# A change to a kernel

A Trainium2 kernel in raw Bass. Each change is traced through the code before it is run; then its result is given, and at the end why.

## The inputs

From the reference program:

~~~python
kernel_name = 'mk_adj_resnorm_d1_adj_r2_537992'
_drawn_inputs = setup_inputs
def setup_inputs(seed: int=0):
    np.random.seed(seed)
    _w = jnp.asarray
    def _rec_inputs():
        import jax
        import jax.numpy as jnp
        _gk = jax.random.key(seed)
        x = -0.0002422 + 1 * jax.random.normal(jax.random.fold_in(_gk, 1), (128, 128, 512), jnp.float32)
        _a = jax.random.bernoulli(jax.random.fold_in(_gk, 2), 0.125, (128, 128, 128))
        adj = _a.astype(jnp.int32)
        return (x, adj)
    x, adj = _rec_inputs()
    def _L0_gnn_setup():
        import jax, jax.numpy as jnp
        import numpy as np
        IN_DIM = 512
        OUT_DIM = 512
        BATCH = 128
        NUM_OBJS = 100
        key = jax.random.key(seed)
        k1, k2, k3, k4, k5 = jax.random.split(key, 5)
        stdv = 1.0 / np.sqrt(OUT_DIM)
        feature = jax.random.normal(k1, (BATCH, NUM_OBJS, IN_DIM), dtype=jnp.float32)
        graph = jax.random.randint(k2, (BATCH, NUM_OBJS, NUM_OBJS), 0, 2, dtype=jnp.int32)
        weight = jax.random.uniform(k3, (IN_DIM, OUT_DIM), dtype=jnp.float32, minval=-stdv, maxval=stdv)
        wq = jax.random.uniform(k4, (IN_DIM, OUT_DIM), dtype=jnp.float32, minval=-stdv, maxval=stdv)
        wk = jax.random.uniform(k5, (IN_DIM, OUT_DIM), dtype=jnp.float32, minval=-stdv, maxval=stdv)
        return {'feature': feature, 'graph': graph, 'weight': weight, 'wq': wq, 'wk': wk}
    _L0_gnn_all = _L0_gnn_setup()
    _L0_gnn_in = {k: v for k, v in _L0_gnn_all.items() if k in ('weight', 'wq', 'wk')}
    del _L0_gnn_all
    return {'x': x, 'adj': adj, 'L0_gnn_weight': _L0_gnn_in['weight'], 'L0_gnn_wq': _L0_gnn_in['wq'], 'L0_gnn_wk': _L0_gnn_in['wk']}
def setup_inputs(seed=0):
    import zlib
    import numpy as np
    out = dict(_drawn_inputs(seed))
    spreads = {}
    factors = {}
    for name, (base, spread) in spreads.items():
        noise = np.random.default_rng([zlib.crc32(name.encode()), seed]).standard_normal(out[name].shape)
        drawn = base * np.exp(spread * noise) if base else spread * noise
        out[name] = jnp.asarray(drawn.astype(out[name].dtype))
    for name, factor in factors.items():
        out[name] = (out[name] * factor).astype(out[name].dtype)
    return out
~~~

## The kernel

This version passes the check below. Parts that the changes do not touch are left out, as marked.

~~~python
from contextlib import ExitStack
import concourse.bass as bass
from concourse import mybir
F32 = mybir.dt.float32
F32R = mybir.dt.float32r
BF16 = mybir.dt.bfloat16
I32 = mybir.dt.int32
ALU = mybir.AluOpType
ACT = mybir.ActivationFunctionType
AX_X = mybir.AxisListType.X
P = 128
BANK = 512
HALF = 256
EPS = 1e-5
WARM_UP = 16
A11, A12, A22, S1, S2, S3, S4 = range(7)
# ... lines 17 to 19 left out
def graph_attention_layernorm(nc, xt, x, adjt, w, wqt, wkt, out):
    pairs = xt.shape[0]
    nodes, d = x.shape[1], x.shape[2]
    chunks = d // P
# ... lines 24 to 28 left out
    with ctx:
        def sb(name, shape, dt=F32, to=ctx):
            return to.enter_context(nc.sbuf_tensor(name, shape, dt))
        def sem(name):
            return ctx.enter_context(nc.semaphore(name))
        m_hi, m_lo = sb("m_hi", [P, 7, 2, HALF], F32R), sb("m_lo", [P, 7, 2, HALF], F32R)
        wy_hi, wy_lo = sb("wy_hi", [P, 4, 2, BANK], F32R), sb("wy_lo", [P, 4, 2, BANK], F32R)
        wr_hi, wr_lo = sb("wr_hi", [P, 3, 2, HALF], F32R), sb("wr_lo", [P, 3, 2, HALF], F32R)
        xo_hi0, xo_lo0 = sb("xo_hi0", [P, 7, 2, HALF], F32R), sb("xo_lo0", [P, 7, 2, HALF], F32R)
        raw = [sb(f"raw{s}", [P, 8, HALF]) for s in range(2)]
        yt = [sb(f"yt{j}", [P, 4, HALF]) for j in range(2)]
        zeros = sb("zeros", [P, BANK], BF16)
# ... lines 41 to 43 left out
        x_sum = [sb(f"x_sum{s}", [P, 2]) for s in range(2)]
        neg_mean = [sb(f"neg_mean{s}", [P, 2]) for s in range(2)]
# ... lines 46 to 49 left out
        with ExitStack() as setup:
# ... lines 51 to 54 left out
            wt = sb("wt", [P, 4, 2, HALF], F32, setup)
        m_raw = wqt_raw
        mt = wkt_raw[:, :, :].rearrange("p a (b c) -> p a b c", b=2)
        xo_hi = [xo_hi0, sb("xo_hi1", [P, 7, 2, HALF], F32R)]
# ... lines 59 to 68 left out
        expd = sb("expd", [P, 2, nodes])
        p_hi, p_lo = sb("p_hi", [P, 2, nodes], F32R), sb("p_lo", [P, 2, nodes], F32R)
# ... lines 71 to 77 stand in the diff
            return t[:, P:P + HALF] if s == 0 else t[:, 0:HALF]
        def alpha_cols(t, s):
            return t[:, 0:P] if s == 0 else t[:, HALF:HALF + P]
        def both_slots(t):
            return t.rearrange("p (a b) -> p a b", b=P)[:, ::3, :]
        def each_pair(t):
            return t.rearrange("p (a b) -> p a b", b=P)
        wqk_loaded = [sem(f"wqk_loaded{o}") for o in range(chunks)]
        w_loaded = sem("w_loaded")
        raw_loaded = [sem(f"raw_loaded{s}") for s in range(2)]
        adj_loaded = [sem(f"adj_loaded{s}") for s in range(2)]
        x_loaded = [sem(f"x_loaded{s}") for s in range(4)]
        stored = [sem(f"stored{s}") for s in range(4)]
# ... lines 91 to 114 stand in the diff
        @block.sync
        def _(sp):
            def load_raw(r, k):
                s = k % 2
                sp.dma_start(raw[s][:, 0:4, :], xt[r * 4 + k, :, :, :]).then_inc(raw_loaded[s], 16)
            def half(r, k):
                q = r * 4 + k
                if there(r, k + 2):
                    if there(r, k):
                        sp.wait_ge(kept_done, q + 1)
                    sp.dma_start(adj_in[k % 2][:, :, :], adjt[q + 2, :, :, :]).then_inc(adj_loaded[k % 2], 16)
                if there(r, k - 2):
                    sp.wait_ge(normalised, q - 1)
                    s = (k - 2) % 4
                    sp.dma_start(out_q[q - 2, :, :, :], x_in[s][:, :, :]).then_inc(stored[s], 16)
                if there(r, k + 1):
                    s = (k + 1) % 4
                    if there(r, k - 3):
# ... lines 133 to 154 stand in the diff
                half(0, k)
            with sp.Fori(1, rounds - 2) as r:
# ... lines 157 to 167 left out
        def _(pe):
            def product(to, left, right, opens):
                (l_hi, l_lo), (r_hi, r_lo) = left, right
                for c in range(2):
                    for n, (lt, rt) in enumerate([(l_hi, r_hi), (l_hi, r_lo), (l_lo, r_hi)]):
                        last = nc.tensor.matmul(to, lt[:, c, :], rt[:, c, :], start=opens and c == n == 0,
                                                stop=c == 1 and n == 2, skip_group_check=not opens)
                return last
            def y_product(k, j, s, to, opens=False):
                cols = slice(j * P, (j + 1) * P)
                return product(to[:, 0:HALF], (m_hi[:, k, :, cols], m_lo[:, k, :, cols]),
                               (xo_hi[s][:, k, :, :], xo_lo[s][:, k, :, :]), opens).then_inc(y_done, 1)
            def v_product(k, slot, s, to, opens=False):
                nodes_of = slice(slot * P, (slot + 1) * P)
                left = xo_hi[s][:, k, :, nodes_of], xo_lo[s][:, k, :, nodes_of]
                if k in (A11, A12, A22, S1):
                    cols = slice(slot * P, slot * P + HALF + P)
                    to, right = to[:, 0:HALF + P], (wy_hi[:, k, :, cols], wy_lo[:, k, :, cols])
                else:
                    to, right = v_cols(to, slot), (wr_hi[:, k - S2, :, :], wr_lo[:, k - S2, :, :])
                return product(to, left, right, opens).then_inc(v_done, 1)
            def half(r, k):
# ... lines 190 to 212 stand in the diff
                if has_v:
                    if after_v:
                        pe.wait_ge(v_c21, q)
                        pe.wait_ge(alpha_added, q)
# ... lines 217 to 236 stand in the diff
                if has_v:
                    pe.wait_ge(v_u2, q + 1)
# ... lines 239 to 256 stand in the diff
                    attend(r, k - 1)
                if has_v:
                    pe.wait_ge(v_u3, q + 1)
# ... lines 260 to 266 stand in the diff
                    pe.wait_ge(v_c22, q + 1)
# ... lines 268 to 276 stand in the diff
                q = r * 4 + k
                s = k % 2
# ... lines 279 to 281 left out
                if there(r, k - 1):
                    pe.wait_ge(residual_done, q * 2)
                for b in range(2):
                    cols = slice(b * d, (b + 1) * d)
                    terms = [(p_hi, v_hi[s]), (p_hi, v_lo[s]), (p_lo, v_hi[s])]
                    for n, (p, v) in enumerate(terms):
                        last = nc.tensor.matmul(attended[b], p[:, b, :], v[:, cols], start=n == 0, stop=n == 2)
# ... lines 289 to 295 stand in the diff
                    c = slice(i * P, (i + 1) * P)
                    terms = [(wq_hi, wk_hi), (wq_hi, wk_lo), (wq_lo, wk_hi)]
                    for n, (a, b) in enumerate(terms):
                        last = nc.tensor.matmul(m_bank[i], a[:, o, c], b[:, o, :], start=o == n == 0,
                                                stop=o == chunks - 1 and n == len(terms) - 1)
                    if o == chunks - 1:
                        last.then_inc(m_done, 1)
# ... lines 303 to 315 left out
        def _(act):
            def x_hi_a11(r, k):
                q, s, pp = r * 4 + k, k // 2 % 2, k % 2
                act.wait_ge(raw_loaded[pp], (r * 2 + k // 2 + 1) * 16)
# ... lines 320 to 351 stand in the diff
                act.wait_ge(y_done, u * EACH + NTH[A12])
                if j == 0:
                    nc.scalar.copy(wy_hi[:, 0, 0, 0:P], y_a[:, 0:P]).then_inc(y_c11_hi, 1)
                    nc.scalar.copy(yt[0][:, 0, P:HALF], y_a[:, P:HALF]).then_inc(y_c11_copied, 1)
                else:
                    nc.scalar.copy(both_slots(wy_hi[:, 0, 1, :]), each_pair(y_a[:, 0:HALF])).then_inc(y_c11_hi, 1)
# ... lines 358 to 364 stand in the diff
                if there(r, k - 1):
# ... lines 366 to 373 stand in the diff
            def y_hi_c12(r, k):
                u = r * 4 + k
                act.wait_ge(y_c12, u + 1)
                nc.scalar.copy(both_slots(wy_hi[:, 1, 1, :]), each_pair(yt[1][:, 1, :])).then_inc(y_hi_done, 1)
            def v_s1_copy(r, k):
                q, s = r * 4 + k, k % 2
                act.wait_ge(v_done, q * EACH + NTH[A11])
# ... lines 381 to 399 left out
            def exponent(r, k):
# ... lines 401 to 404 left out
                for b in range(2):
                    last = nc.scalar.activation(expd[:, b, :], masked[:, b, :], ACT.Exp, bias=neg_max[:, b:b + 1],
                                                accum_out=row_sum[:, b:b + 1])
                last.then_inc(exp_done, 1)
            def p_high(r, k):
# ... lines 410 to 413 left out
                for b in range(2):
                    last = nc.scalar.activation(p_hi[:, b, :], expd[:, b, :], ACT.Identity, scale=row_inv[:, b:b + 1])
# ... lines 416 to 421 stand in the diff
                                                accum_out=square_sum[t][:, b:b + 1])
                last.then_inc(squared, 1)
            def normalise(r, k):
                q, s, t = r * 4 + k, k % 4, k % 2
                act.wait_ge(offset_done, q + 1)
                for b in range(2):
                    last = nc.scalar.activation(x_in[s][:, b, :], x_in[s][:, b, :], ACT.Identity,
                                                bias=offset[t][:, b:b + 1], scale=rstd[t][:, b:b + 1])
# ... lines 430 to 437 stand in the diff
                    v_s1_copy(r, k)
                if j == 0 and there(r, k):
                    y_hi_c12(r, k + 1)
                if there(r, k + 2):
                    y_s1_copy(r, k + 2)
                if there(r, k + 4):
                    x_hi_a11(r, k + 4)
                if there(r, k - 1):
                    exponent(r, k - 1)
                if there(r, k):
                    copy_alpha(r, k)
                if there(r, k - 1):
                    p_high(r, k - 1)
                if j == 1 and there(r, k + 1):
                    y_hi_first_slot(r, k + 1)
                if there(r, k - 2):
                    square(r, k - 2)
                if there(r, k + 4):
                    x_hi_s123(r, k + 4)
                if there(r, k):
                    v_c11(r, k)
                if there(r, k + 2):
                    y_c11(r, k + 2)
                if there(r, k - 2):
                    normalise(r, k - 2)
                if there(r, k + 4):
# ... lines 464 to 509 stand in the diff
                for k in range(4):
# ... lines 511 to 518 left out
        def _(dve):
            def low(lo, whole, hi):
                return nc.vector.tensor_tensor(lo, whole, hi.bitcast(F32), ALU.subtract)
            def add(to, one, other):
                return nc.vector.tensor_tensor(to, one, other, ALU.add)
# ... lines 524 to 532 stand in the diff
                dve.wait_ge(y_done, u * EACH + NTH[S2])
                add(yt[j][:, 1, :], y_b[:, 0:HALF], yt[j][:, 3, :]).then_inc(y_u2, 1)
            def y_u3_c22(r, k):
                u, j = r * 4 + k, k % 2
                dve.wait_ge(y_done, u * EACH + NTH[S3])
                add(yt[j][:, 2, :], y_b[:, 0:HALF], yt[j][:, 3, :]).then_inc(y_u3, 1)
                dve.wait_ge(y_u3, u + 1)
                add(yt[j][:, 2, :], y_c[:, 0:HALF], yt[j][:, 2, :]).then_inc(y_c22, 1)
            def y_c11_low(r, k):
                u, j = r * 4 + k, k % 2
                dve.wait_ge(y_c11_hi, u + 1)
                if j == 0:
                    dve.wait_ge(y_c11_copied, r * 2 + k // 2 + 1)
                    low(wy_lo[:, 0, 0, 0:P], y_a[:, 0:P], wy_hi[:, 0, 0, 0:P]).then_inc(y_c11_lo, 1)
                else:
                    low(both_slots(wy_lo[:, 0, 1, :]), each_pair(y_a[:, 0:HALF]), both_slots(wy_hi[:, 0, 1, :])
                        ).then_inc(y_c11_lo, 1)
            def y_c21_add(r, k):
# ... lines 551 to 556 stand in the diff
                dve.wait_ge(y_u2, u + 1)
                add(yt[j][:, 1, :], y_c[:, 0:HALF], yt[j][:, 1, :]).then_inc(y_c12, 1)
            def v_u2_add(r, k):
                q, s = r * 4 + k, k % 2
                dve.wait_ge(v_s1, q + 1)
                dve.wait_ge(v_done, q * EACH + NTH[S2])
# ... lines 563 to 611 left out
            def p_low(r, k):
                q = r * 4 + k
                dve.wait_ge(p_hi_done, q + 1)
                for b in range(2):
                    last = nc.vector.scalar_tensor_tensor(out=p_lo[:, b, :], in0=expd[:, b, :], scalar=row_inv[:, b:b + 1],
                                                          in1=p_hi[:, b, :].bitcast(F32), op0=ALU.mult, op1=ALU.subtract)
                last.then_inc(p_lo_done, 1)
# ... lines 619 to 635 stand in the diff
                nc.vector.tensor_scalar(var_eps[t][:, :], square_sum[t][:, :], 1.0 / d, EPS, ALU.mult, ALU.add
                                        ).then_inc(var_done, 1)
            def half(r, k):
# ... lines 639 to 658 left out
                if there(r, k + 2):
                    y_u3_c22(r, k + 2)
# ... lines 661 to 663 left out
                if there(r, k + 2):
# ... lines 665 to 719 stand in the diff
                for k in range(4):
# ... lines 721 to 728 left out
        def _(pool):
# ... lines 730 to 754 stand in the diff
                low(wy_lo[:, 1:4, 0, 0:P], yt[0][:, 1:4, 0:P], wy_hi[:, 1:4, 0, 0:P]).then_inc(y_lo_done, 1)
            def y_lo_second_slot(r, k):
                u = r * 4 + k
# ... lines 758 to 769 stand in the diff
                low(both_slots(wy_lo[:, 1, 1, :]), each_pair(yt[1][:, 1, :]), both_slots(wy_hi[:, 1, 1, :])
                    ).then_inc(y_lo_done, 1)
# ... lines 772 to 780 left out
            def root(r, k):
# ... lines 782 to 787 left out
                nc.gpsimd.tensor_tensor(offset[t][:, :], neg_mean[t][:, :], rstd[t][:, :], ALU.mult).then_inc(offset_done, 1)
            def half(r, k):
# ... lines 790 to 802 stand in the diff
                    root(r, k - 2)
                if there(r, k + 4):
                    x_lo_part(r, k + 4, S1, S4, 2)
                if there(r, k + 5):
                    sums(r, k + 5)
                if j == 1 and there(r, k + 1):
                    y_lo_second_slot(r, k + 1)
                if there(r, k + 4):
                    x_lo_part(r, k + 4, S4, S4 + 1, 4)
# ... lines 812 to 816 left out
            nc.gpsimd.tensor_tensor(wt[:, 1, :, :], block_of(w_raw, 1, 2), block_of(w_raw, 1, 1), ALU.subtract
                                    ).then_inc(wt_done, 1)
            nc.gpsimd.tensor_tensor(wt[:, 3, :, :], block_of(w_raw, 2, 2), block_of(w_raw, 1, 2), ALU.subtract
                                    ).then_inc(wt_done, 1)
            pool.wait_ge(wt_done, 1)
            nc.gpsimd.tensor_tensor(wt[:, 2, :, :], block_of(w_raw, 2, 2), wt[:, 1, :, :], ALU.subtract
                                    ).then_inc(wt_done, 1)
# ... lines 824 to 838 stand in the diff
                for k in range(4):
# ... lines 840 to 846 left out
def kernel(x, adj, L0_gnn_weight, L0_gnn_wq, L0_gnn_wk):
# ... lines 848 to 852 left out
    pairs, chunks = batch // 2, d // P
# ... lines 854 to 873 left out
~~~

## The check

Each version is built for the chip and then run in the instruction-level simulator with its race detector on. The run must end, and the outputs must be finite and agree with the reference within bounds. A version can fail by a data race, a semaphore race, a deadlock, NaN or inf, wrong values, a read of memory that it has not written, or a refusal by the build. The simulator fills memory that was never written with NaN and refuses most reads of bytes that still belong to an earlier tile.

## Change 1, to the kernel above

~~~diff
--- before.py
+++ after.py
@@ -71,7 +71,7 @@
         bank = [ctx.enter_context(nc.psum_tensor(f"bank{i}", [P, BANK], F32))[:, :] for i in range(8)]
         v_a, v_b, v_c, y_a, y_b, y_c = bank[0:6]
         attended = bank[6:8]
-        m_bank = [bank[0], bank[1], bank[2], bank[6]]
+        m_bank = [bank[0], bank[1], bank[6], bank[7]]
         def block_of(t, h, g):
             return t[:, 2 * h - 2:2 * h, (g - 1) * HALF:g * HALF]
         def v_cols(t, s):
@@ -91,24 +91,29 @@
         m_done, y_done, v_done, attn_done = sem("m_done"), sem("y_done"), sem("v_done"), sem("attn_done")
         half_set, zeros_set = sem("half_set"), sem("zeros_set")
         wqk_hi_done, wqk_split = sem("wqk_hi_done"), sem("wqk_split")
-        m_copied, mt_done, m_hi_done, m_split = sem("m_copied"), sem("mt_done"), sem("m_hi_done"), sem("m_split")
-        wt_done, w_hi_done, w_split = sem("wt_done"), sem("w_hi_done"), sem("w_split")
-        x_hi_done = sem("x_hi_done")
+        m_copied, m_hi_done, m_split = sem("m_copied"), sem("m_hi_done"), sem("m_split")
+        mt_done = sem("mt_done")
+        wt_done, w_hi_done, wt_hi_done = sem("wt_done"), sem("w_hi_done"), sem("wt_hi_done")
+        w_split, wt_split = sem("w_split"), sem("wt_split")
+        x_hi_done = [sem(f"x_hi_done{s}") for s in range(2)]
         y_s1, y_c11_hi, y_c11_copied, y_hi_done = sem("y_s1"), sem("y_c11_hi"), sem("y_c11_copied"), sem("y_hi_done")
         v_s1, v_c11_hi, v_rest_hi, alpha_copied = sem("v_s1"), sem("v_c11_hi"), sem("v_rest_hi"), sem("alpha_copied")
         exp_done, p_hi_done, squared, normalised = sem("exp_done"), sem("p_hi_done"), sem("squared"), sem("normalised")
-        x_lo_a = sem("x_lo_a")
+        x_lo_a = [sem(f"x_lo_a{s}") for s in range(2)]
         y_u2, y_u3, y_c22, y_c21, y_c12, y_c11_lo = (
             sem("y_u2"), sem("y_u3"), sem("y_c22"), sem("y_c21"), sem("y_c12"), sem("y_c11_lo"))
         v_u2, v_u3, v_c22, v_c21, v_c12, v_c11_lo, v_rest_lo = (
             sem("v_u2"), sem("v_u3"), sem("v_c22"), sem("v_c21"), sem("v_c12"), sem("v_c11_lo"), sem("v_rest_lo"))
+        y_d_second, y_dc21_lo = sem("y_d_second"), sem("y_dc21_lo")
         alpha_added, masked_done, max_done, inv_done, p_lo_done = (
             sem("alpha_added"), sem("masked_done"), sem("max_done"), sem("inv_done"), sem("p_lo_done"))
         residual_done, mean_done, var_done = sem("residual_done"), sem("mean_done"), sem("var_done")
-        x_sums, x_lo_s = sem("x_sums"), sem("x_lo_s")
-        y_d, y_lo_done = sem("y_d"), sem("y_lo_done")
+        x_sums = [sem(f"x_sums{s}") for s in range(2)]
+        x_lo_s = [sem(f"x_lo_s{s}") for s in range(2)]
+        y_d_first, y_lo_done = sem("y_d_first"), sem("y_lo_done")
         kept_done, rstd_done, offset_done = sem("kept_done"), sem("rstd_done"), sem("offset_done")
-        M_PARTS, W_PARTS = 7, 5
+        M_PARTS, W_PARTS, WT_PARTS = 7, 3, 2
+        M_NTH = {k: n + 1 for n, k in enumerate((A11, S1, S2, A12, S3, S4, A22))}
         def there(r, k):
             return not isinstance(r, int) or 0 <= 4 * r + k < pairs
         block = ctx.enter_context(nc.Block())
@@ -133,22 +138,23 @@
                         sp.wait_ge(stored[s], (r + (k + 1) // 4) * 16)
                     sp.dma_start(x_in[s][:, :, :], x_q[q + 1, :, :, :]).then_inc(x_loaded[s], 16)
                 if there(r, k + 6):
-                    sp.wait_ge(x_lo_a, q * 2 + 10)
-                    sp.wait_ge(x_lo_s, q * 2 + 10)
+                    sp.wait_ge(x_lo_a[k % 2], (r * 2 + k // 2) * 2 + 6)
+                    sp.wait_ge(x_lo_s[k % 2], (r * 2 + k // 2) * 2 + 6)
                     load_raw(r, k + 6)
             for o in range(chunks):
                 sp.dma_start(wqt_raw[:, o, :], wqt[:, o, :]).then_inc(wqk_loaded[o], 16)
                 if o >= 2:
                     sp.dma_start(wkt_raw[:, o, :], wkt[:, o, :]).then_inc(wqk_loaded[o], 16)
-            load_raw(0, 0)
-            load_raw(0, 1)
+                if o in (1, 2):
+                    load_raw(0, o - 1)
             sp.dma_start(w_raw[:, :, :], w).then_inc(w_loaded, 16)
             for k in range(2):
-                sp.wait_ge(x_lo_a, k * 2 + 2)
-                sp.wait_ge(x_lo_s, k * 2 + 2)
+                sp.wait_ge(x_lo_a[k], 2)
+                sp.wait_ge(x_lo_s[k], 2)
                 load_raw(0, k + 2)
             sp.wait_ge(m_split, M_PARTS)
             sp.wait_ge(w_split, W_PARTS)
+            sp.wait_ge(wt_split, WT_PARTS)
             half(-1, 2)
             half(-1, 3)
             for k in range(4):
@@ -190,23 +196,26 @@
                 q = r * 4 + k
                 u = q + 2
                 slot, j = k % 2, k % 2
+                group = r * 2 + k // 2
+                next_group = group + 1
                 s, s_next = k // 2 % 2, (k // 2 + 1) % 2
                 has_v, has_y = there(r, k), there(r, k + 2)
                 after_v, after_y = there(r, k - 1), there(r, k + 1)
                 if has_v:
                     if not there(r, k - 1):
                         pe.wait_ge(w_split, W_PARTS)
+                        pe.wait_ge(wt_split, WT_PARTS)
                     pe.wait_ge(y_c11_lo, q - slot + 2)
                     if slot == 1:
-                        pe.wait_ge(y_lo_done, (q - 1) * 2 + 2)
+                        pe.wait_ge(y_lo_done, group * 3 + 2)
                     if after_v:
                         pe.wait_ge(v_c11_lo, q)
                     v_product(A11, slot, s, v_a, opens=True)
                 if has_y:
                     if j == 0:
-                        pe.wait_ge(x_lo_a, (u + 1) * 2 + 1)
+                        pe.wait_ge(x_lo_a[1], next_group * 2 + 1)
                     if not there(r, k + 1):
-                        pe.wait_ge(m_split, 1)
+                        pe.wait_ge(m_split, M_NTH[A11])
                     else:
                         pe.wait_ge(y_c11_lo, u)
                     y_product(A11, j, s_next, y_a, opens=True)
@@ -217,20 +226,22 @@
                     v_product(S2, slot, s, v_b, opens=True)
                 if has_y:
                     if j == 0:
-                        pe.wait_ge(x_lo_s, (u + 1) * 2 + 1)
+                        pe.wait_ge(x_lo_s[1], next_group * 2 + 1)
                     if not there(r, k + 1):
-                        pe.wait_ge(m_split, 2)
+                        pe.wait_ge(m_split, M_NTH[S2])
                     else:
                         pe.wait_ge(y_c21, u)
                     y_product(S2, j, s_next, y_b, opens=True)
                 if has_v:
                     if after_v:
                         pe.wait_ge(v_c12, q)
-                    pe.wait_ge(y_lo_done, (q - slot) * 2 + 3)
+                    if slot == 0:
+                        pe.wait_ge(y_lo_done, group * 3 + 1)
+                    pe.wait_ge(y_dc21_lo, group + 1)
                     v_product(S1, slot, s, v_c, opens=True)
                 if has_y:
                     if not there(r, k + 1):
-                        pe.wait_ge(m_split, 3)
+                        pe.wait_ge(m_split, M_NTH[S1])
                     else:
                         pe.wait_ge(y_c12, u)
                     y_product(S1, j, s_next, y_c, opens=True)
@@ -239,18 +250,18 @@
                     v_product(S3, slot, s, v_b)
                 if has_y:
                     if not there(r, k + 1):
-                        pe.wait_ge(m_split, 4)
+                        pe.wait_ge(m_split, M_NTH[S3])
                     pe.wait_ge(y_u2, u + 1)
                     y_product(S3, j, s_next, y_b)
                 if has_v:
                     pe.wait_ge(v_s1, q + 1)
-                    pe.wait_ge(y_lo_done, (q - slot) * 2 + 4)
+                    pe.wait_ge(y_lo_done, group * 3 + 3)
                     v_product(A12, slot, s, v_a)
                 if has_y:
                     if j == 0:
-                        pe.wait_ge(x_lo_a, (u + 1) * 2 + 2)
+                        pe.wait_ge(x_lo_a[1], next_group * 2 + 2)
                     if not there(r, k + 1):
-                        pe.wait_ge(m_split, 5)
+                        pe.wait_ge(m_split, M_NTH[A12])
                     pe.wait_ge(y_s1, u + 1)
                     y_product(A12, j, s_next, y_a)
                 if there(r, k - 1):
@@ -260,7 +271,7 @@
                     v_product(A22, slot, s, v_b)
                 if has_y:
                     if not there(r, k + 1):
-                        pe.wait_ge(m_split, 6)
+                        pe.wait_ge(m_split, M_NTH[A22])
                     pe.wait_ge(y_u3, u + 1)
                     y_product(A22, j, s_next, y_b)
                 if has_v:
@@ -268,9 +279,9 @@
                     v_product(S4, slot, s, v_c)
                 if has_y:
                     if j == 0:
-                        pe.wait_ge(x_lo_s, (u + 1) * 2 + 2)
+                        pe.wait_ge(x_lo_s[1], next_group * 2 + 2)
                     if not there(r, k + 1):
-                        pe.wait_ge(m_split, M_PARTS)
+                        pe.wait_ge(m_split, M_NTH[S4])
                     pe.wait_ge(y_c22, u + 1)
                     y_product(S4, j, s_next, y_c)
             def attend(r, k):
@@ -289,7 +300,7 @@
                     last.then_inc(attn_done, 1)
             pe.wait_ge(zeros_set, 1)
             for _ in range(WARM_UP):
-                nc.tensor.matmul(bank[7], zeros[:, 0:P], zeros[:, :], start=True, stop=True)
+                nc.tensor.matmul(bank[2], zeros[:, 0:P], zeros[:, :], start=True, stop=True)
             for o in range(chunks):
                 pe.wait_ge(wqk_split, 2 * (o + 1))
                 for i in range(chunks):
@@ -320,32 +331,35 @@
                 if there(r, k - 4):
                     act.wait_ge(v_done, (q - 4) * EACH + NTH[A11])
                 nc.scalar.copy(xo_hi[s][:, A11, :, pp * P:(pp + 1) * P], raw[pp][:, 1, :].rearrange("p (c n) -> p c n", c=2)
-                               ).then_inc(x_hi_done, 1)
+                               ).then_inc(x_hi_done[pp], 1)
             def x_hi_s123(r, k):
                 q, s, pp = r * 4 + k, k // 2 % 2, k % 2
-                act.wait_ge(x_sums, q * 4 + 3)
+                act.wait_ge(x_sums[pp], (r * 2 + k // 2) * 4 + 3)
                 if there(r, k - 4):
                     act.wait_ge(v_done, (q - 4) * EACH + NTH[S3])
                 nc.scalar.copy(xo_hi[s][:, S1:S4, :, pp * P:(pp + 1) * P],
-                               raw[pp][:, 4:7, :].rearrange("p k (c n) -> p k c n", c=2)).then_inc(x_hi_done, 1)
+                               raw[pp][:, 4:7, :].rearrange("p k (c n) -> p k c n", c=2)).then_inc(x_hi_done[pp], 1)
             def x_hi_a2(r, k):
                 q, s, pp = r * 4 + k, k // 2 % 2, k % 2
                 if there(r, k - 4):
                     act.wait_ge(v_done, (q - 4) * EACH + NTH[A22])
                 nc.scalar.copy(xo_hi[s][:, A12:S1, :, pp * P:(pp + 1) * P],
-                               raw[pp][:, 2:4, :].rearrange("p k (c n) -> p k c n", c=2)).then_inc(x_hi_done, 1)
+                               raw[pp][:, 2:4, :].rearrange("p k (c n) -> p k c n", c=2)).then_inc(x_hi_done[pp], 1)
             def x_hi_s4(r, k):
                 q, s, pp = r * 4 + k, k // 2 % 2, k % 2
-                act.wait_ge(x_sums, q * 4 + 4)
+                act.wait_ge(x_sums[pp], (r * 2 + k // 2) * 4 + 4)
                 if there(r, k - 4):
                     act.wait_ge(v_done, (q - 4) * EACH + NTH[S4])
                 nc.scalar.copy(xo_hi[s][:, S4, :, pp * P:(pp + 1) * P], raw[pp][:, 7, :].rearrange("p (c n) -> p c n", c=2)
-                               ).then_inc(x_hi_done, 1)
+                               ).then_inc(x_hi_done[pp], 1)
             def y_s1_copy(r, k):
                 u, j = r * 4 + k, k % 2
                 act.wait_ge(y_done, u * EACH + NTH[A11])
                 if there(r, k - 2):
-                    act.wait_ge(y_lo_done, (u - j) * 2 - 2 + j * 2)
+                    before = r * 2 + k // 2 - 1
+                    act.wait_ge(y_lo_done, before * 3 + 2 + j)
+                    if j == 1:
+                        act.wait_ge(y_dc21_lo, before + 1)
                 nc.scalar.copy(yt[j][:, 3, :], y_a[:, 0:HALF]).then_inc(y_s1, 1)
             def y_c11(r, k):
                 u, j = r * 4 + k, k % 2
@@ -358,7 +372,7 @@
             def y_hi_first_slot(r, k):
                 u = r * 4 + k
                 act.wait_ge(y_c12, u + 1)
-                act.wait_ge(y_d, u + 1)
+                act.wait_ge(y_d_first, r * 2 + k // 2 + 1)
                 nc.scalar.copy(wy_hi[:, 1:4, 0, 0:P], yt[0][:, 1:4, 0:P]).then_inc(y_hi_done, 1)
             def y_hi_second_slot(r, k):
                 u = r * 4 + k
@@ -366,8 +380,7 @@
                     act.wait_ge(v_done, (u - 1) * EACH + NTH[A22])
                 nc.scalar.copy(wy_hi[:, 0:4, 0, 3 * P:BANK], yt[0][:, 0:4, P:HALF]).then_inc(y_hi_done, 1)
             def y_hi_d_c21(r, k):
-                u = r * 4 + k
-                act.wait_ge(y_d, u + 1)
+                act.wait_ge(y_d_second, r * 2 + k // 2 + 1)
                 for n in (2, 3):
                     last = nc.scalar.copy(both_slots(wy_hi[:, n, 1, :]), each_pair(yt[1][:, n, :]))
                 last.then_inc(y_hi_done, 1)
@@ -416,6 +429,10 @@
                 last.then_inc(p_hi_done, 1)
             def square(r, k):
                 q, s, t = r * 4 + k, k % 4, k % 2
+                act.wait_ge(residual_done, q * 2 + 2)
+                if there(r, k - 2):
+                    act.wait_ge(offset_done, q - 1)
+                nc.scalar.activation(neg_mean[t][:, :], x_sum[t][:, :], ACT.Copy, scale=-1.0 / d).then_inc(mean_done, 1)
                 act.wait_ge(mean_done, q + 1)
                 for b in range(2):
                     last = nc.scalar.activation(squares[:, b, :], x_in[s][:, b, :], ACT.Square, bias=neg_mean[t][:, b:b + 1],
@@ -430,8 +447,6 @@
                 last.then_inc(normalised, 1)
             def half(r, k):
                 j = k % 2
-                if j == 0 and there(r, k):
-                    y_hi_d_c21(r, k + 1)
                 if there(r, k - 1):
                     v_rest(r, k - 1)
                 if there(r, k):
@@ -464,46 +479,75 @@
                     x_hi_a2(r, k + 4)
                 if j == 1 and there(r, k + 1):
                     y_hi_second_slot(r, k + 1)
+                if j == 1 and there(r, k + 2):
+                    y_hi_d_c21(r, k + 2)
                 if there(r, k + 4):
                     x_hi_s4(r, k + 4)
             for o in range(2):
                 act.dma_start(wkt_raw[:, o, :], wkt[:, o, :]).then_inc(wqk_loaded[o], 16)
             act.wait_ge(half_set, 1)
             nc.scalar.activation(ignored[:, :], minus_half[:, :], ACT.Exp)
-            for o in range(chunks):
+            def wqk_hi(o):
                 act.wait_ge(wqk_loaded[o], 32)
                 nc.scalar.copy(wq_hi[:, o, :], wqt_raw[:, o, :]).then_inc(wqk_hi_done, 1)
                 nc.scalar.copy(wk_hi[:, o, :], wkt_raw[:, o, :]).then_inc(wqk_hi_done, 1)
-            for k in range(2):
-                x_hi_a11(0, k)
-                x_hi_s123(0, k)
-                x_hi_a2(0, k)
-                x_hi_s4(0, k)
+            def copy_m(i):
+                act.wait_ge(m_done, i + 1)
+                nc.scalar.copy(m_raw[:, i, :], m_bank[i]).then_inc(m_copied, 1)
+            def m_hi_raw(k, h, g, copied):
+                act.wait_ge(m_copied, copied)
+                nc.scalar.copy(m_hi[:, k, :, :], block_of(m_raw, h, g)).then_inc(m_hi_done, 1)
+            def m_hi_sum(k, nth):
+                act.wait_ge(mt_done, nth)
+                nc.scalar.copy(m_hi[:, k, :, :], mt[:, k - A22 if k != A22 else 0, :, :]).then_inc(m_hi_done, 1)
+            wqk_hi(0)
+            wqk_hi(1)
+            x_hi_a11(0, 0)
+            wqk_hi(2)
+            x_hi_s123(0, 0)
+            x_hi_a2(0, 0)
+            wqk_hi(3)
+            x_hi_s4(0, 0)
+            x_hi_a11(0, 1)
+            x_hi_s123(0, 1)
+            x_hi_a2(0, 1)
+            x_hi_s4(0, 1)
+            copy_m(0)
+            copy_m(1)
+            m_hi_raw(A11, 1, 1, 2)
+            copy_m(2)
+            copy_m(3)
+            m_hi_sum(S1, 1)
+            m_hi_sum(S2, 2)
+            m_hi_raw(A12, 2, 1, 4)
+            y_s1_copy(0, 0)
+            m_hi_sum(S3, 3)
+            m_hi_raw(S4, 2, 2, 4)
+            m_hi_sum(A22, 4)
             act.wait_ge(w_loaded, 16)
             nc.scalar.copy(wy_hi[:, A11, :, P:P + HALF], block_of(w_raw, 1, 1)).then_inc(w_hi_done, 1)
             nc.scalar.copy(wy_hi[:, A12, :, P:P + HALF], block_of(w_raw, 2, 1)).then_inc(w_hi_done, 1)
             nc.scalar.copy(wr_hi[:, S4 - S2, :, :], block_of(w_raw, 2, 2)).then_inc(w_hi_done, 1)
-            for i in range(chunks):
-                act.wait_ge(m_done, i + 1)
-                nc.scalar.copy(m_raw[:, i, :], m_bank[i]).then_inc(m_copied, 1)
-            act.wait_ge(m_copied, 4)
-            nc.scalar.copy(m_hi[:, A11, :, :], block_of(m_raw, 1, 1)).then_inc(m_hi_done, 1)
-            act.wait_ge(mt_done, 2)
-            nc.scalar.copy(m_hi[:, S2, :, :], mt[:, S2 - A22, :, :]).then_inc(m_hi_done, 1)
-            nc.scalar.copy(m_hi[:, S1, :, :], mt[:, S1 - A22, :, :]).then_inc(m_hi_done, 1)
-            act.wait_ge(mt_done, 3)
-            nc.scalar.copy(m_hi[:, S3, :, :], mt[:, S3 - A22, :, :]).then_inc(m_hi_done, 1)
-            nc.scalar.copy(m_hi[:, A12, :, :], block_of(m_raw, 2, 1)).then_inc(m_hi_done, 1)
-            act.wait_ge(mt_done, 4)
-            nc.scalar.copy(m_hi[:, A22, :, :], mt[:, 0, :, :]).then_inc(m_hi_done, 1)
-            nc.scalar.copy(m_hi[:, S4, :, :], block_of(m_raw, 2, 2)).then_inc(m_hi_done, 1)
             act.wait_ge(wt_done, 4)
-            nc.scalar.copy(wy_hi[:, A22:S2, :, P:P + HALF], wt[:, 0:2, :, :]).then_inc(w_hi_done, 1)
-            nc.scalar.copy(wr_hi[:, 0:2, :, :], wt[:, 2:4, :, :]).then_inc(w_hi_done, 1)
+            nc.scalar.copy(wr_hi[:, 0:2, :, :], wt[:, 2:4, :, :]).then_inc(wt_hi_done, 1)
+            y_c11(0, 0)
+            nc.scalar.copy(wy_hi[:, A22:S2, :, P:P + HALF], wt[:, 0:2, :, :]).then_inc(wt_hi_done, 1)
+            y_s1_copy(0, 1)
             act.wait_ge(m_split, M_PARTS)
             act.wait_ge(w_split, W_PARTS)
-            half(-1, 2)
-            half(-1, 3)
+            act.wait_ge(wt_split, WT_PARTS)
+            x_hi_a11(0, 2)
+            x_hi_s123(0, 2)
+            y_hi_first_slot(0, 0)
+            x_hi_a11(0, 3)
+            y_c11(0, 1)
+            y_hi_second_slot(0, 0)
+            x_hi_a2(0, 2)
+            y_hi_d_c21(0, 1)
+            x_hi_s4(0, 2)
+            x_hi_s123(0, 3)
+            x_hi_a2(0, 3)
+            x_hi_s4(0, 3)
             for k in range(4):
                 half(0, k)
             with act.Fori(1, rounds - 2) as r:
@@ -524,9 +568,9 @@
             def x_lo_part(r, k, k0, k1, nth, done):
                 q, s, pp = r * 4 + k, k // 2 % 2, k % 2
                 n = slice(pp * P, (pp + 1) * P)
-                dve.wait_ge(x_hi_done, q * 4 + nth)
+                dve.wait_ge(x_hi_done[pp], (r * 2 + k // 2) * 4 + nth)
                 low(xo_lo[s][:, k0:k1, :, n], raw[pp][:, k0 + 1:k1 + 1, :].rearrange("p k (c n) -> p k c n", c=2),
-                    xo_hi[s][:, k0:k1, :, n]).then_inc(done, 1)
+                    xo_hi[s][:, k0:k1, :, n]).then_inc(done[pp], 1)
             def y_u2_add(r, k):
                 u, j = r * 4 + k, k % 2
                 dve.wait_ge(y_s1, u + 1)
@@ -551,6 +595,15 @@
                 u, j = r * 4 + k, k % 2
                 dve.wait_ge(y_done, u * EACH + NTH[A22])
                 add(yt[j][:, 3, :], y_b[:, 0:HALF], yt[j][:, 3, :]).then_inc(y_c21, 1)
+            def y_diff(r, k):
+                u = r * 4 + k
+                dve.wait_ge(y_c21, u + 1)
+                nc.vector.tensor_tensor(yt[1][:, 2, :], yt[1][:, 2, :], yt[1][:, 3, :], ALU.subtract).then_inc(y_d_second, 1)
+            def y_lo_d_c21(r, k):
+                dve.wait_ge(y_hi_done, (r * 2 + k // 2) * 4 + 3)
+                for n in (2, 3):
+                    last = low(both_slots(wy_lo[:, n, 1, :]), each_pair(yt[1][:, n, :]), both_slots(wy_hi[:, n, 1, :]))
+                last.then_inc(y_dc21_lo, 1)
             def y_c12_add(r, k):
                 u, j = r * 4 + k, k % 2
                 dve.wait_ge(y_done, u * EACH + NTH[S4])
@@ -619,17 +672,13 @@
             def residual(r, k):
                 q, s, t = r * 4 + k, k % 4, k % 2
                 dve.wait_ge(x_loaded[s], (r + k // 4 + 1) * 16)
+                if there(r, k - 2):
+                    dve.wait_ge(mean_done, q - 1)
                 for b in range(2):
                     dve.wait_ge(attn_done, q * 2 + b + 1)
                     nc.vector.scalar_tensor_tensor(out=x_in[s][:, b, :], in0=attended[b], scalar=0.0, in1=x_in[s][:, b, :],
                                                    op0=ALU.add, op1=ALU.add, accum_out=x_sum[t][:, b:b + 1]
                                                    ).then_inc(residual_done, 1)
-            def mean(r, k):
-                q, t = r * 4 + k, k % 2
-                dve.wait_ge(residual_done, q * 2 + 2)
-                if there(r, k - 2):
-                    dve.wait_ge(offset_done, q - 1)
-                nc.vector.tensor_scalar(neg_mean[t][:, :], x_sum[t][:, :], -1.0 / d, None, ALU.mult).then_inc(mean_done, 1)
             def variance(r, k):
                 q, t = r * 4 + k, k % 2
                 dve.wait_ge(squared, q + 1)
@@ -665,55 +714,74 @@
                     y_c11_low(r, k + 2)
                 if there(r, k - 1):
                     residual(r, k - 1)
-                    mean(r, k - 1)
                 if there(r, k):
                     v_c21_add(r, k)
                     mask_second(r, k)
                 if there(r, k + 2):
                     y_c21_add(r, k + 2)
+                    if k % 2 == 1:
+                        y_diff(r, k + 2)
                 if there(r, k + 4):
                     x_lo_part(r, k + 4, A12, S1, 3, x_lo_a)
-            for o in range(chunks):
+                if k % 2 == 1 and there(r, k + 2):
+                    y_lo_d_c21(r, k + 2)
+            def wqk_lo(o):
                 for n, (lo, whole, hi) in enumerate([(wq_lo, wqt_raw, wq_hi), (wk_lo, wkt_raw, wk_hi)]):
                     dve.wait_ge(wqk_hi_done, 2 * o + n + 1)
                     low(lo[:, o, :], whole[:, o, :], hi[:, o, :]).then_inc(wqk_split, 1)
-            for k in range(2):
-                x_lo_part(0, k, A11, A12, 1, x_lo_a)
-                x_lo_part(0, k, S1, S4, 2, x_lo_s)
-                x_lo_part(0, k, A12, S1, 3, x_lo_a)
-                x_lo_part(0, k, S4, S4 + 1, 4, x_lo_s)
+            def m_sum(k, one, other):
+                nc.vector.tensor_tensor(mt[:, k, :, :], one, other, ALU.subtract).then_inc(mt_done, 1)
+            def m_lo_of(k, whole, nth):
+                dve.wait_ge(m_hi_done, nth)
+                low(m_lo[:, k, :, :], whole, m_hi[:, k, :, :]).then_inc(m_split, 1)
+            m_t4, m_t1, m_t2, m_t3 = range(4)
+            wqk_lo(0)
+            wqk_lo(1)
+            x_lo_part(0, 0, A11, A12, 1, x_lo_a)
+            wqk_lo(2)
+            x_lo_part(0, 0, S1, S4, 2, x_lo_s)
+            wqk_lo(3)
+            x_lo_part(0, 0, A12, S1, 3, x_lo_a)
+            x_lo_part(0, 0, S4, S4 + 1, 4, x_lo_s)
+            x_lo_part(0, 1, A11, A12, 1, x_lo_a)
+            x_lo_part(0, 1, S1, S4, 2, x_lo_s)
+            x_lo_part(0, 1, A12, S1, 3, x_lo_a)
+            x_lo_part(0, 1, S4, S4 + 1, 4, x_lo_s)
+            dve.wait_ge(m_copied, 2)
+            m_sum(m_t1, block_of(m_raw, 1, 2), block_of(m_raw, 1, 1))
+            m_lo_of(A11, block_of(m_raw, 1, 1), 1)
             dve.wait_ge(m_copied, 4)
-            nc.vector.tensor_tensor(mt[:, S1 - A22, :, :], block_of(m_raw, 1, 2), block_of(m_raw, 1, 1), ALU.subtract
-                                    ).then_inc(mt_done, 1)
             dve.wait_ge(mt_done, 1)
-            nc.vector.tensor_tensor(mt[:, S2 - A22, :, :], block_of(m_raw, 2, 2), mt[:, S1 - A22, :, :], ALU.subtract
-                                    ).then_inc(mt_done, 1)
-            dve.wait_ge(m_hi_done, 1)
-            low(m_lo[:, A11, :, :], block_of(m_raw, 1, 1), m_hi[:, A11, :, :]).then_inc(m_split, 1)
-            dve.wait_ge(m_hi_done, 2)
-            low(m_lo[:, S2, :, :], mt[:, S2 - A22, :, :], m_hi[:, S2, :, :]).then_inc(m_split, 1)
-            nc.vector.tensor_tensor(mt[:, S3 - A22, :, :], block_of(m_raw, 2, 2), block_of(m_raw, 1, 2), ALU.subtract
-                                    ).then_inc(mt_done, 1)
-            dve.wait_ge(m_hi_done, 3)
-            low(m_lo[:, S1, :, :], mt[:, S1 - A22, :, :], m_hi[:, S1, :, :]).then_inc(m_split, 1)
-            dve.wait_ge(mt_done, 2)
-            nc.vector.tensor_tensor(mt[:, 0, :, :], block_of(m_raw, 2, 1), mt[:, S2 - A22, :, :], ALU.subtract
-                                    ).then_inc(mt_done, 1)
-            dve.wait_ge(m_hi_done, 4)
-            low(m_lo[:, S3, :, :], mt[:, S3 - A22, :, :], m_hi[:, S3, :, :]).then_inc(m_split, 1)
-            dve.wait_ge(m_hi_done, 5)
-            low(m_lo[:, A12, :, :], block_of(m_raw, 2, 1), m_hi[:, A12, :, :]).then_inc(m_split, 1)
-            dve.wait_ge(m_hi_done, 6)
-            low(m_lo[:, A22, :, :], mt[:, 0, :, :], m_hi[:, A22, :, :]).then_inc(m_split, 1)
-            dve.wait_ge(m_hi_done, 7)
-            low(m_lo[:, S4, :, :], block_of(m_raw, 2, 2), m_hi[:, S4, :, :]).then_inc(m_split, 1)
-            dve.wait_ge(w_hi_done, 3)
+            m_sum(m_t2, block_of(m_raw, 2, 2), mt[:, m_t1, :, :])
+            m_lo_of(S1, mt[:, m_t1, :, :], 2)
+            m_sum(m_t3, block_of(m_raw, 2, 2), block_of(m_raw, 1, 2))
+            m_lo_of(S2, mt[:, m_t2, :, :], 3)
+            m_sum(m_t4, block_of(m_raw, 2, 1), mt[:, m_t2, :, :])
+            m_lo_of(A12, block_of(m_raw, 2, 1), 4)
+            m_lo_of(S3, mt[:, m_t3, :, :], 5)
+            y_u2_add(0, 0)
+            m_lo_of(S4, block_of(m_raw, 2, 2), 6)
+            m_lo_of(A22, mt[:, m_t4, :, :], 7)
+            y_u3_c22(0, 0)
             cols = slice(P, P + HALF)
+            dve.wait_ge(w_hi_done, 2)
             low(wy_lo[:, A11, :, cols], block_of(w_raw, 1, 1), wy_hi[:, A11, :, cols]).then_inc(w_split, 1)
             low(wy_lo[:, A12, :, cols], block_of(w_raw, 2, 1), wy_hi[:, A12, :, cols]).then_inc(w_split, 1)
+            y_c11_low(0, 0)
+            y_c21_add(0, 0)
+            y_c12_add(0, 0)
+            dve.wait_ge(w_hi_done, 3)
             low(wr_lo[:, S4 - S2, :, :], block_of(w_raw, 2, 2), wr_hi[:, S4 - S2, :, :]).then_inc(w_split, 1)
-            half(-1, 2)
-            half(-1, 3)
+            y_u2_add(0, 1)
+            y_u3_c22(0, 1)
+            x_lo_part(0, 2, A11, A12, 1, x_lo_a)
+            y_c11_low(0, 1)
+            y_c21_add(0, 1)
+            y_diff(0, 1)
+            x_lo_part(0, 3, A11, A12, 1, x_lo_a)
+            x_lo_part(0, 2, A12, S1, 3, x_lo_a)
+            y_lo_d_c21(0, 1)
+            x_lo_part(0, 3, A12, S1, 3, x_lo_a)
             for k in range(4):
                 half(0, k)
             with dve.Fori(1, rounds - 2) as r:
@@ -730,25 +798,25 @@
             def low(lo, whole, hi):
                 return nc.gpsimd.tensor_tensor(lo, whole, hi.bitcast(F32), ALU.subtract)
             def sums(r, k):
-                q, pp = r * 4 + k, k % 2
+                pp = k % 2
                 t = raw[pp]
                 pool.wait_ge(raw_loaded[pp], (r * 2 + k // 2 + 1) * 16)
-                nc.gpsimd.tensor_tensor(t[:, 4, :], t[:, 0, :], t[:, 3, :], ALU.add).then_inc(x_sums, 1)
-                nc.gpsimd.tensor_tensor(t[:, 6, :], t[:, 1, :], t[:, 0, :], ALU.subtract).then_inc(x_sums, 1)
-                pool.wait_ge(x_sums, q * 4 + 1)
-                nc.gpsimd.tensor_tensor(t[:, 5, :], t[:, 4, :], t[:, 1, :], ALU.subtract).then_inc(x_sums, 1)
-                pool.wait_ge(x_sums, q * 4 + 3)
-                nc.gpsimd.tensor_tensor(t[:, 7, :], t[:, 2, :], t[:, 5, :], ALU.subtract).then_inc(x_sums, 1)
+                nc.gpsimd.tensor_tensor(t[:, 4, :], t[:, 0, :], t[:, 3, :], ALU.add).then_inc(x_sums[pp], 1)
+                nc.gpsimd.tensor_tensor(t[:, 6, :], t[:, 1, :], t[:, 0, :], ALU.subtract).then_inc(x_sums[pp], 1)
+                pool.wait_ge(x_sums[pp], (r * 2 + k // 2) * 4 + 1)
+                nc.gpsimd.tensor_tensor(t[:, 5, :], t[:, 4, :], t[:, 1, :], ALU.subtract).then_inc(x_sums[pp], 1)
+                pool.wait_ge(x_sums[pp], (r * 2 + k // 2) * 4 + 3)
+                nc.gpsimd.tensor_tensor(t[:, 7, :], t[:, 2, :], t[:, 5, :], ALU.subtract).then_inc(x_sums[pp], 1)
             def x_lo_part(r, k, k0, k1, nth):
                 q, s, pp = r * 4 + k, k // 2 % 2, k % 2
                 n = slice(pp * P, (pp + 1) * P)
-                pool.wait_ge(x_hi_done, q * 4 + nth)
+                pool.wait_ge(x_hi_done[pp], (r * 2 + k // 2) * 4 + nth)
                 low(xo_lo[s][:, k0:k1, :, n], raw[pp][:, k0 + 1:k1 + 1, :].rearrange("p k (c n) -> p k c n", c=2),
-                    xo_hi[s][:, k0:k1, :, n]).then_inc(x_lo_s, 1)
+                    xo_hi[s][:, k0:k1, :, n]).then_inc(x_lo_s[pp], 1)
             def y_diff(r, k):
-                u, j = r * 4 + k, k % 2
+                u = r * 4 + k
                 pool.wait_ge(y_c21, u + 1)
-                nc.gpsimd.tensor_tensor(yt[j][:, 2, :], yt[j][:, 2, :], yt[j][:, 3, :], ALU.subtract).then_inc(y_d, 1)
+                nc.gpsimd.tensor_tensor(yt[0][:, 2, :], yt[0][:, 2, :], yt[0][:, 3, :], ALU.subtract).then_inc(y_d_first, 1)
             def y_lo_first_slot(r, k):
                 u = r * 4 + k
                 pool.wait_ge(y_hi_done, u * 2 + 1)
@@ -758,12 +826,6 @@
                 pool.wait_ge(y_hi_done, u * 2 + 2)
                 low(wy_lo[:, 0:4, 0, 3 * P:BANK], yt[0][:, 0:4, P:HALF], wy_hi[:, 0:4, 0, 3 * P:BANK]
                     ).then_inc(y_lo_done, 1)
-            def y_lo_d_c21(r, k):
-                u = r * 4 + k
-                pool.wait_ge(y_hi_done, (u - 1) * 2 + 3)
-                for n in (2, 3):
-                    last = low(both_slots(wy_lo[:, n, 1, :]), each_pair(yt[1][:, n, :]), both_slots(wy_hi[:, n, 1, :]))
-                last.then_inc(y_lo_done, 1)
             def y_lo_c12(r, k):
                 u = r * 4 + k
                 pool.wait_ge(y_hi_done, (u - 1) * 2 + 4)
@@ -790,13 +852,12 @@
                 j = k % 2
                 if there(r, k):
                     edges_here(r, k)
-                if there(r, k + 1):
+                if j == 1 and there(r, k + 1):
                     y_diff(r, k + 1)
+                if j == 0 and there(r, k):
+                    y_lo_c12(r, k + 1)
                 if there(r, k):
                     keep(r, k)
-                if j == 0 and there(r, k):
-                    y_lo_d_c21(r, k + 1)
-                    y_lo_c12(r, k + 1)
                 if j == 1 and there(r, k + 1):
                     y_lo_first_slot(r, k + 1)
                 if there(r, k - 2):
@@ -824,15 +885,22 @@
             pool.wait_ge(wt_done, 3)
             nc.gpsimd.tensor_tensor(wt[:, 0, :, :], block_of(w_raw, 2, 1), wt[:, 2, :, :], ALU.subtract
                                     ).then_inc(wt_done, 1)
+            sums(0, 2)
+            pool.wait_ge(wt_hi_done, 1)
+            low(wr_lo[:, 0:2, :, :], wt[:, 2:4, :, :], wr_hi[:, 0:2, :, :]).then_inc(wt_split, 1)
             cols = slice(P, P + HALF)
-            pool.wait_ge(w_hi_done, 4)
-            low(wy_lo[:, A22:S2, :, cols], wt[:, 0:2, :, :], wy_hi[:, A22:S2, :, cols]).then_inc(w_split, 1)
-            pool.wait_ge(w_hi_done, 5)
-            low(wr_lo[:, 0:2, :, :], wt[:, 2:4, :, :], wr_hi[:, 0:2, :, :]).then_inc(w_split, 1)
+            pool.wait_ge(wt_hi_done, 2)
+            low(wy_lo[:, A22:S2, :, cols], wt[:, 0:2, :, :], wy_hi[:, A22:S2, :, cols]).then_inc(wt_split, 1)
             pool.wait_ge(half_set, 1)
-            sums(0, 2)
-            half(-1, 2)
-            half(-1, 3)
+            y_diff(0, 0)
+            x_lo_part(0, 2, S1, S4, 2)
+            y_lo_first_slot(0, 0)
+            sums(0, 3)
+            x_lo_part(0, 3, S1, S4, 2)
+            x_lo_part(0, 2, S4, S4 + 1, 4)
+            sums(0, 4)
+            y_lo_second_slot(0, 0)
+            x_lo_part(0, 3, S4, S4 + 1, 4)
             for k in range(4):
                 half(0, k)
             with pool.Fori(1, rounds - 2) as r:
~~~

### Trace

1. Hunks in order.
 - `m_bank` moves from banks 0, 1, 2, 6 to 0, 1, 6, 7. The warm-up moves to bank 2.
 - Semaphores: `wt_hi_done` and `wt_split` split off; `x_hi_done`, `x_lo_a`, `x_lo_s`, `x_sums` become one per parity; `y_d` becomes `y_d_first` and `y_d_second`; `y_dc21_lo` is new. W_PARTS is 3, WT_PARTS is 2, and `M_NTH` is added.
 - sync: per-parity waits, and raw loads moved among the weight loads.
 - tensor: new counts for `y_lo_done`, `y_dc21_lo`, `x_lo_*[1]`, `m_split`.
 - scalar: new counts, the mean moved into `square`, `y_hi_d_c21` moved to the end of odd halves, prologue written out.
 - vector: `y_diff` and `y_lo_d_c21` for yt[1] added, `mean` removed, `residual` waits `mean_done`, prologue written out.
 - gpsimd: `y_diff` for yt[0] only, `y_lo_d_c21` gone, `y_lo_c12` before `keep`, prologue written out.

2. PSUM. Banks 0 and 1 become `v_a`, `v_b`; 6 and 7 become `attended`; y uses 3, 4, 5. Could a y or v product hit a bank still being copied? The first y product waits `m_split` 1, and its bank 3 holds no part of M. The first v product follows y products that waited `m_split` 7, which needs `m_copied` 4. The warm-up in bank 2 and the first S1 v product are both TensorE, whose matmuls complete in order, and that product opens with start. Closed.

3. M splitting. ACT order: A11, S1, S2, A12, S3, S4, A22, giving `m_hi_done` 1 to 7. DVE `m_lo_of` uses nth 1 to 7 in that order, matching `M_NTH`. `m_sum` order t1, t2, t3, t4 gives `mt_done` 1 to 4; ACT waits 1, 2, 3, 4 for S1, S2, S3, A22. Slots: S1-A22=1, S2=2, S3=3, A22=0, equal to `m_t1, m_t2, m_t3, m_t4 = 1, 2, 3, 0`. A11 and t1 read chunks 0 and 1, covered by `m_copied` 2. t4 reads t2 on the same engine, where the Trainium skill (VectorE, the DRAIN) warns that program order alone is unsafe; `m_lo_of(S2)` has waited `m_hi_done` 3, which ACT raises after `mt_done` 2. `mt` overlays `wkt_raw`: `m_done` comes after `wqk_split` 8, so its readers have finished.

4. Weights. `w_hi_done` 1, 2, 3 are A11, A12, S4; DVE waits 2, then 3. ACT writes `wr_hi` (`wt_hi_done` 1), then `wy_hi` (2); Pool uses 1 for `wr_lo`, 2 for `wy_lo`. Splits total 3 and 2, and PE, ACT and SP wait for both.

5. Reused setup memory. Tensors after the setup block, such as `xo_hi1`, may lie on it. ACT touches `xo_hi[1]` first in `x_hi_a11(0, 2)`, after all three split waits. DVE `x_lo_part(0, 2, ...)` waits `x_hi_done[0]` 5 and Pool's waits 6, both raised after those waits. What ACT does earlier (`y_s1_copy`, `y_c11`) touches `yt` and `wy_hi`, allocated outside setup. SP waits the same three.

6. Per-parity counts. Pair p has index p//2. SP at (-1,2): (-2+1)*2+6=4, so pair 2's two lows precede pair 4's load. At (0,0) it waits 6, pair 4 before pair 6. `x_hi_done[0]` for pair 2 reaches 5, 6, 7, 8 as a11, s123, a2, s4, the order ACT issues. PE waits only `x_lo_a[1]`; is the even pair's low write ordered? The prologue issues A11 for 2, then 3, and A12 for 2, then 3; steady halves put even before odd. One engine's instructions run FIFO (VectorE) or per-core FIFO (Pool, whose completion needs all cores), so the later completion covers the earlier one. `x_lo_s` gets increments from DVE for pairs 0 and 1, then from Pool; pair 2's load waits `x_lo_s[0]` 2 (pair 3's waits `[1]`), so the two sources are ordered.

7. Prologue deadlock walk. PE (-1,2): A11 needs `m_split` 1; S2 needs 3; S1 needs 2; S3 needs 5 and `y_u2` 1. ACT performs `y_s1_copy(0,0)` before S3's high, needing only y A11. DVE performs `y_u2_add(0,0)` after split 5. A22 needs 7 and `y_u3` 1, and DVE's `y_u3_c22` needs only S3. ACT waits `wt_done` 4, which Pool reaches unaided. `sums(0,2)` needs load 2, which needs pair 0's lows, done early. PE (-1,3) needs `y_c11_lo` 1, `y_c21` 1, `y_c12` 1, all present. `y_s1_copy(0,1)` precedes ACT's split waits, and DVE reaches the third `w_split` before needing `y_s1` 2. Pool's `sums(0,4)` needs `x_lo_s[0]` 4 (its own preceding S4 part) and `x_lo_a[0]` 4. That DVE step is A12 of pair 2, preceding `y_lo_d_c21`. No cycle.

8. Is `y_c12_add(0,1)` missing from DVE's prologue? Only (0,0) is there. The call inside `half` is in left-out lines; PE's half(0,0) runs S4 of pair 2, and a call at `k + 1` would run (0,1) in half(0,0), consistent with (0,0) belonging to half(-1,3). The printed lines show no contradiction.

9. y highs. Per group, `y_hi_done` is first slot +1, second +2, d_c21 +3, c12 +4. Half(0,1) issues first(0,2), second(0,2), d_c21(0,3); half(0,2) issues c12(0,3). DVE waits 4g+3: for (0,3), g=1, 7. Pool waits 4g+4. `y_lo_done` is now 3 per group: first, second, c12. PE waits 3g+2 for A11 slot 1, 3g+1 plus `y_dc21_lo` g+1 for S1, 3g+3 for A12. A22 follows those.

10. Moved write. d_c21 writes `wy_hi[:, 2:4, 1]` in both slots one half earlier. Can PE's slot 1 product still be reading? In half(0,1) ACT first runs `y_hi_second_slot(0,2)`, waiting `v_done` for pair 1's A22. S1 of pair 1 precedes A22 on PE. DVE's low write waits the high. Its wait at the half's end needs A22 of pair k, which needs `v_u3` and attend(k-1), whose printed DVE-side needs are issued earlier. Closed.

11. `yt[1]` reuse: `y_s1_copy` for pair 3 has before=0, waiting `y_lo_done` 3 and `y_dc21_lo` 1, so both readers are done. For pair 2 it waits 2, both `yt[0]` lows. DVE's `y_diff` waits `y_c21` u+1; the u3/c22 value was completed before A22's inputs. Groups 1 and later count likewise; in the last round both engines skip by the same `there(r, k+2)`.

12. Mean. ACT reads `x_sum` after `residual_done` q*2+2, writes `neg_mean` after `offset_done` q-1, and waits `mean_done` q+1 before using it as bias. `residual` waits `mean_done` q-1 before replacing `x_sum`; pair k-3's mean ran in half k-1. Pool's offset follows var, which follows `squared`, hence the mean; root's own waits are left out. A Copy with immediate scale over [P,2] is an ordinary ACTIVATE.

13. Pool's `y_lo_c12` before `keep`: ACT's c12 copy depends on DVE's `y_c12_add`. A cycle would need DVE to wait for this pair's `keep` first, in left-out lines; the printed `mask_second(r, k)` comes later, among the residual steps. Slight open risk.

14. Weighing. No fault is found. The riskiest new access is the early d_c21 write into `wy_hi`, closed by the `v_done` A22 wait in `y_hi_second_slot`. The unseen DVE order before `keep` is the remaining doubt, a possible deadlock. The forecast is a pass.

Verdict before the run: it passes the check (chance of passing: 87 in 100).

### Result

The version passed the check. It also gave the right result on a Trainium2 chip.

## Why change 1 passed

A near version failed with a data race:

~~~text
RaceCondition: Single-core race (core 0)
READ(wy_hi) without proper synchronization with prior op WRITE(wy_hi) which is Activation instruction #51, but this READ is only synchronized with Activation instructions through #49.
Prior Instruction I-2377 : ACT TensorCopy out=[dt.float32r@wy_hi_set+384:[[4096, 128], [1024, 4], [1, 128]]] in=[dt.float32@yt0_set+128:[[1024, 128], [256, 4], [1, 128]]]  update:S[y_hi_done]++1
[cut]
~~~

From that version to this one:

~~~diff
--- before.py
+++ after.py
@@ -542,4 +542,5 @@
             x_hi_a11(0, 3)
             y_c11(0, 1)
+            y_hi_second_slot(0, 0)
             x_hi_a2(0, 2)
             y_hi_d_c21(0, 1)
@@ -547,5 +548,4 @@
             x_hi_s123(0, 3)
             x_hi_a2(0, 3)
-            y_hi_second_slot(0, 0)
             x_hi_s4(0, 3)
             for k in range(4):
~~~

The easiest break is the scalar prologue, where `y_hi_done` is a bare count shared by four writers. In this version ACT issues `y_hi_first_slot(0, 0)`, `y_hi_second_slot(0, 0)`, `y_hi_d_c21(0, 1)`, so counts 1, 2, 3 mean what the readers assume: Pool's `y_lo_second_slot` waits `u * 2 + 2`, which is 2.

The near version put the second-slot copy after `y_hi_d_c21(0, 1)`, `x_hi_s4(0, 2)`, `x_hi_s123(0, 3)` and `x_hi_a2(0, 3)`. Count 2 then came from `y_hi_d_c21`. The message names the prior write: offset 384 with four blocks of 128 is `wy_hi[:, 0:4, 0, 3 * P:BANK]`. The reader is not named; it is likely Pool's `y_lo_second_slot(0, 0)`. Its preceding `x_lo_part(0, 3, S1, S4, 2)` waits for `x_hi_s123(0, 3)`, two ACT instructions before the copy, which fits "through #49" against #51.

The deciding rule comes from code and message: where one engine makes the increments, a count orders a reader after the write it needs if that write's increment is among those counted, not if it comes later. The rest holds too: per-parity semaphores are counted per pair index, `M_NTH` matches ACT's copy order, and in the steady loop the `v_done` wait in `y_hi_second_slot` covers the early `y_hi_d_c21` write.

The trace in hindsight. The forecast was right. Step 9 decided it: it gave second slot +2 and d_c21 +3 per group. It traced ACT's order only for half(0,1) and half(0,2), not the written-out prologue, where the near version broke; step 14 named another place as riskiest. One supporting clause is false: step 11 says the c22 value in `yt[1]` was completed before A22's inputs. PE's A22 waits only `y_u3`, which is raised before the c22 add, and it is S4 that waits `y_c22`. The conclusion stands because `y_diff` waits for `y_c21`, raised by an add that VectorE issues after the c22 add and, being strict FIFO, completes after it. Steps 8 and 13 rested on left-out vector lines (the call of `y_c12_add` for pair 1, and its order against `keep`), and step 12 left `root`'s waits unseen; the pass settles these for the simulator, and the chip run gave the right result.

To carry over. When a software-pipelined prologue is written out by hand, list each engine's increments of every shared counting semaphore in issue order, and check that each wait value still names the write its reader needs.
